# A change to a kernel

A Trainium2 kernel in raw Bass. Each change is traced through the code before it is run; then its result is given, and at the end why.

## The inputs

From the reference program:

~~~python
kernel_name = 'mk_gnn_preln_d2_gnn_r8_1e8d78'
~~~

The reference program's inputs, by name, type and shape:

~~~text
x: float32 [3750, 256]
src: int32 [120000]
dst: int32 [120000]
edge_type_8: int32 [120000]
L0_gnn_conv_weights: float32 [8, 4, 256, 64]
L0_gnn_attn_l: float32 [8, 4, 64]
L0_gnn_attn_r: float32 [8, 4, 64]
L0_gnn_h_bias: float32 [256]
L1_gnn_basis: float32 [4, 256, 256]
L1_gnn_comp: float32 [8, 4]
L1_gnn_loop_w: float32 [256, 256]
L1_gnn_h_bias: float32 [256]
L1_gnn_ln_gamma: float32 [256]
L1_gnn_ln_beta: float32 [256]
~~~

## The kernel

This version passes the check below. Parts that the changes do not touch are left out, as marked.

~~~python
from contextlib import ExitStack
import concourse.bass as bass
import numpy as np
from concourse import mybir
N, E, D, NREL, NH, HD = 3750, 120000, 256, 8, 4, 64
NB = 30
TAIL = N - (NB - 1) * 128
PAIRS = (E + NB * 255) // 256
CH = 2 * PAIRS
G = 32
GROUPS = [(k, min(G, CH - k)) for k in range(0, CH, G)]
KT = -(-CH // 128)
ER, EC = 125, 960
EP = E + 128
ROW0 = D + NH
FAR = 1048576.0
NEG = -1e30
CUT = 1e31
BIG = float(2.0**100)
# ... lines 20 to 23 left out
class Queue:
    def __init__(self, sem, lag=0):
        self.items, self.sem, self.n, self.lag = [], sem, 0, lag
    def __call__(self, fn, *waits):
        if self.lag and self.n >= self.lag:
            waits = (*waits, (self.sem, self.n + 1 - self.lag))
        self.n += 1
        self.items.append((fn, waits, (self.sem, 1)))
        return (self.sem, self.n)
    def quiet(self, fn, *waits):
        self.items.append((fn, waits, None))
    def dma(self, stream, fn, *waits):
        stream[1] += 16
        self.items.append((fn, waits, (stream[0], 16)))
        return (stream[0], stream[1])
    def last(self):
        return (self.sem, self.n)
    def play(self, eng):
        seen = {}
        for fn, waits, inc in self.items:
            for w in waits:
                if w is not None and seen.get(w[0].num, 0) < w[1]:
                    eng.wait_ge(w[0], w[1])
                    seen[w[0].num] = w[1]
            ins = fn(eng)
            if inc is not None:
                ins.then_inc(inc[0], inc[1])
def program(nc, x, src, dst, et, w0, al, ar, hb0, basis, comp, loopw, hb1, gam, bet, out):
    tab0 = nc.dram_tensor("tab0", [NB * 128 * NREL, ROW0], F32).ap()
    tab1 = nc.dram_tensor("tab1", [NB * 128 * NREL, D], F32).ap()
    w1d = nc.dram_tensor("w1d", [128, 18 * 256], F32).ap()
    sdst = nc.dram_tensor("sdst", [EP, 1], F32).ap()
# ... lines 56 to 61 stand in the diff
        def sb(name, shape, dt=F32):
            return ctx.enter_context(nc.sbuf_tensor(name, shape, dt))
        def sem(name):
            return ctx.enter_context(nc.semaphore(name))
        def stream(name):
            return [sem(name), 0]
        X = sb("X", [128, NB, D])
        ACC = sb("ACC", [128, NB * ROW0])
        Z = sb("Z", [128, 2 * G * ROW0])
        FE = Z[:, :].rearrange("p (s k f) -> p s k f", s=2, f=ROW0)
        ST = Z[:, 0:2 * NREL * ROW0].rearrange("p (s r f) -> p s r f", s=2, f=ROW0)
        z0 = 2 * NREL * ROW0
        W0 = Z[:, z0:z0 + 4096].rearrange("p (c n) -> p c n", c=2)
        BAS = Z[:, z0 + 4096:z0 + 6144].rearrange("p (c b o) -> p c b o", c=2, b=4)
        PRD = Z[:, z0 + 6144:z0 + 8192]
        ALR = Z[:, z0 + 8192:z0 + 12288].rearrange("p (a n) -> p a n", a=2)
# ... lines 78 to 93 stand in the diff
        ones = sb("ones", [128, 128])
        k9, n9 = GROUPS[-1]
        sel9 = sb("sel9", [128, 4 * n9])
        rows = sb("rows", [128, 4, D])
        cmp_ = sb("cmp", [128, 32])
        wel = sb("wel", [128, 2, 64])
        st6 = sb("st6", [128, NB, 6])
        mv = sb("mv", [128, NB, 2])
# ... lines 102 to 107 left out
        H0 = sb("H0", [128, 2, D])
        io30 = sb("io30", [128, NB])
        kid = sb("kid", [128, KT])
# ... lines 111 to 118 left out
        t830 = sb("t830", [128, KT, NB])
        bk = sb("bk", [128, KT])
        lo = sb("lo", [128, KT])
        off = sb("off", [128, KT])
        offi = sb("offi", [128, KT], I32)
        bkc = sb("bkc", [128, KT])
        bkt = sb("bkt", [KT, 128])
        b260 = sb("b260", [KT, 128], I32)
        b32 = sb("b32", [KT, 128], I32)
# ... lines 128 to 133 stand in the diff
        DTS = sb("DTS", [128, 128])
        QQ = sb("QQ", [128, 129])
        FW = sb("FW", [128, 128])
        BW = sb("BW", [128, 128])
        MX = sb("MX", [128, 128])
        ZR = sb("ZR", [128, 128])
        EX = sb("EX", [128, 128])
        PK = sb("PK", [128, 4])
# ... lines 142 to 148 stand in the diff
        CC = sb("CC", [128, 2])
        g4 = sb("g4", [1, 8, 4])
        gdl = sb("gdl", [1, 4])
        sp4 = sb("sp4", [1, 4])
        F4 = sb("F4", [128, 4])
        nxi = sb("nxi", [ER, 1], I32)
        nxt = sb("nxt", [ER, 1])
        vio = sb("vio", [1, 1])
        flag = sb("flag", [1, 1], I32)
        qi = TH[0:ER, :, :].rearrange("p k r -> p (k r)").bitcast(I32).rearrange("p (a q) -> p a q", a=2)
        qf_ = ERM[0:ER, 0:16, :].rearrange("p k r -> p (k r)").rearrange("p (a q) -> p a q", a=4)
        qc = sb("qc", [ER, 8])
        qn = sb("qn", [ER, 2], I32)
        qs = FW[0:ER, 0:60].rearrange("p (a n) -> p a n", a=2)
        PB = [ctx.enter_context(nc.psum_tensor(f"PB{i}", [128, 512], F32)) for i in range(8)]
        V, S, P = (Queue(sem(f"s_{n}"), lag=2) for n in ("dve", "act", "pool"))
# ... lines 165 to 170 stand in the diff
        def v(fn, *w):
            return V(fn, V.last(), *w)
        zx = V(lambda e: e.memset(X[:, NB - 1, :], 0.0))
        Y.dma(d_e, lambda e: e.dma_start(DN.bitcast(I32), dst.rearrange("(p c) -> p c", c=EC)))
        Y.dma(d_e, lambda e: e.dma_start(SN.bitcast(I32), src.rearrange("(p c) -> p c", c=EC)))
        zn = V(lambda e: e.memset(nxi[:, :], 1 << 20))
        Y.dma(d_e, lambda e: e.dma_start(nxi[0:ER - 1, :], dst[EC:E].rearrange("(p c) -> p c", c=EC)[:, 0:1]), zn)
        got_e = Y.dma(d_e, lambda e: e.dma_start(TN.bitcast(I32), et.rearrange("(p c) -> p c", c=EC)))
        full = (NB - 1) * 128
        Y.dma(d_x, lambda e: e.dma_start(X[:, 0:NB - 1, :], x[0:full, :].rearrange("(b p) f -> p b f", p=128)))
        got_x = Y.dma(d_x, lambda e: e.dma_start(X[0:TAIL, NB - 1, :], x[full:N, :]), zx)
        wv = w0.rearrange("r h (c p) d -> c p (r h) d", p=128)
        for c in range(2):
            S.dma(d_w, lambda e, c=c: e.dma_start(
                W0[:, c, :].rearrange("p (a d) -> p a d", d=HD), wv[c]))
        for a, t in enumerate((al, ar)):
            got_w = S.dma(d_w, lambda e, a=a, t=t: e.dma_start(
                ALR[:, a, :], t.rearrange("(o r) h d -> o (r h d)", o=1).to_broadcast([128, 2048])))
        for c in range(2):
            S.dma(d_m, lambda e, c=c: e.dma_start(
                BAS[:, c, :, :], basis.rearrange("b (c p) o -> c p b o", p=128)[c]))
        S.dma(d_m, lambda e: e.dma_start(
            cmp_[:, :], comp.rearrange("(o r) b -> o (r b)", o=1).to_broadcast([128, 32])))
        for i, t in enumerate((hb0, hb1, gam, bet)):
            got_m = S.dma(d_m, lambda e, i=i, t=t: e.dma_start(
                rows[:, i, :], t.rearrange("(o n) -> o n", o=1).to_broadcast([128, D])))
        P(lambda e: e.memset(ident[:, :], 0.0))
        P(lambda e: e.memset(sel[:, :, :], 0.0))
        P(lambda e: e.memset(ones[:, :], 1.0))
        P(lambda e: e.memset(zer[:, :], 0.0))
        P(lambda e: e.memset(QQ[:, :], 0.0))
        P(lambda e: e.memset(ACC[:, :], 0.0))
        P(lambda e: e.memset(gdl[:, :], -1.0))
        P(lambda e: e.memset(sp4[:, :], 0.0))
        P(lambda e: e.memset(cnp[:, :], 0.0))
        P(lambda e: e.iota(iob[:, :], [[1, 128]], base=0, channel_multiplier=0,
                           allow_small_or_imprecise_dtypes=True))
        P(lambda e: e.iota(io30[:, :], [[1, NB]], base=0, channel_multiplier=0,
                           allow_small_or_imprecise_dtypes=True))
        c1 = P(lambda e: e.iota(kid[:, :], [[128, KT]], base=0, channel_multiplier=1,
                                allow_small_or_imprecise_dtypes=True))
        P(lambda e: e.affine_select(out=ident[:, :], in_=ident[:, :], compare_op=ALU.not_equal, fill=1.0,
                                    base=0, pattern=[[-1, 128]], channel_multiplier=1), c1)
        consts = P(lambda e: e.affine_select(
# ... lines 215 to 220 stand in the diff
        def norm_scale(after):
            v(lambda e: e.tensor_scalar(ve[:, :], mv[:, :, 1], 1e-5, None, ALU.add), after)
            a = S(lambda e: e.activation(sd[:, :], ve[:, :], ACT.Sqrt), V.last())
            V(lambda e: e.reciprocal(rs[:, :], sd[:, :]), a)
            return v(lambda e: e.scalar_tensor_tensor(nmr[:, :], mv[:, :, 0], -1.0, rs[:, :], ALU.mult, ALU.mult))
        for b in range(NB):
            V(lambda e, b=b: e.bn_stats(st6[:, b, :], X[:, b, :]), got_x if b else got_x)
            v(lambda e, b=b: e.bn_aggr(mv[:, b, :], st6[:, b, :]))
        norm0 = norm_scale(None)
        for a in range(2):
            for c in range(2):
                v(lambda e, a=a, c=c: e.tensor_tensor(PRD, W0[:, c, :], ALR[:, a, :], ALU.mult), got_w)
                got_wel = v(lambda e, a=a, c=c: e.tensor_reduce(
                    wel[:, c, 32 * a:32 * a + 32], PRD.rearrange("p (n d) -> p n d", d=HD), AX, ALU.add))
# ... lines 235 to 237 left out
        def sort_if_needed(e):
            di, dr = qi[:, 1, 0:1], qi[:, 0, 0:ER]
            drf, eq, tree, lower = (qf_[:, i, :] for i in range(4))
            dcf, tot, rank, cnt, new, key, last, pos = (qc[:, i:i + 1] for i in range(8))
# ... lines 242 to 251 left out
            def total(link, to):
                w = 64
                while w:
# ... lines 255 to 257 left out
            def piece(i, second):
                link, done = chain(q_c[second], i * (28 if second else 26))
                e.dma_start(di, dst[bass.ds(i * ER, ER)].rearrange("(p o) -> p o", o=1)).then_inc(q_l[second], 16)
                e.dma_start(dr, dst[bass.ds(i * ER, ER)].rearrange("(o q) -> o q", o=1).to_broadcast([ER, ER]))\
                    .then_inc(q_l[second], 16)
                if second:
                    e.dma_start(key, okey[bass.ds(i * ER, ER)].rearrange("(p o) -> p o", o=1)).then_inc(q_l[second], 16)
                hold(q_l[second], (i + 1) * (48 if second else 32))
                e.indirect_dma_start(cnt, None, place, bass.IndirectOffsetOnAxis(ap=di, axis=0)).then_inc(q_g[second], 16)
# ... lines 267 to 281 left out
                if second:
                    link(e.tensor_tensor(pos, cnt, rank, ALU.add))
                    link(e.tensor_copy(qn[:, 1:2], pos))
                    at = bass.IndirectOffsetOnAxis(ap=qn[:, 1:2], axis=0)
                    e.indirect_dma_start(sdst, at, dcf, None).then_inc(q_p[second], 16)
                    e.indirect_dma_start(skey, at, key, None).then_inc(q_p[second], 16)
# ... lines 288 to 290 left out
            with e.If(e.value_load(flag[0:1, 0:1], min_val=0, max_val=E) > 0):
# ... lines 292 to 312 left out
                e.dma_start(eq[:, 0:ER], rtot.rearrange("(o q) -> o q", o=1).to_broadcast([ER, ER])).then_inc(q_0, 16)
# ... lines 314 to 323 left out
        state = {}
        def edge_steps():
# ... lines 326 to 352 left out
            v(lambda e: e.scalar_tensor_tensor(nbf[:, :], stt[:, 1:NB + 1], 255.0, stt[:, 0:NB], ALU.add, ALU.subtract))
# ... lines 354 to 357 left out
            v(lambda e: e.tensor_tensor(bse[:, :], inc[:, :], nch[:, :], ALU.subtract))
            v(lambda e: e.scalar_tensor_tensor(bse[:, :], bse[:, :], -128.0, stt[:, 0:NB], ALU.mult, ALU.add))
            yield
            kb = kid[:, :].unsqueeze(2).to_broadcast([128, KT, NB])
            def over(t):
                return t[:, :].unsqueeze(1).to_broadcast([128, KT, NB])
            v(lambda e: e.tensor_tensor(t830[:, :, :], over(inc), kb, ALU.is_le))
            v(lambda e: e.tensor_reduce(bk[:, :], t830[:, :, :], AX, ALU.add))
            v(lambda e: e.tensor_tensor(t830[:, :, :], over(io30),
                                        bk[:, :].unsqueeze(2).to_broadcast([128, KT, NB]), ALU.is_equal))
            v(lambda e: e.tensor_tensor(t830[:, :, :], t830[:, :, :], over(bse), ALU.mult))
            v(lambda e: e.tensor_reduce(off[:, :], t830[:, :, :], AX, ALU.add))
            v(lambda e: e.scalar_tensor_tensor(off[:, :], kid[:, :], 128.0, off[:, :], ALU.mult, ALU.add))
            v(lambda e: e.tensor_scalar(off[:, :], off[:, :], float(E), None, ALU.min))
            o = v(lambda e: e.tensor_copy(offi[:, :], off[:, :]))
            v(lambda e: e.tensor_scalar(lo[:, :], bk[:, :], 128.0, None, ALU.mult))
            b_ = v(lambda e: e.tensor_scalar(bkc[:, :], bk[:, :], float(NB - 1), None, ALU.min))
            m = T(lambda e: e.transpose(PB[5][0:KT, 256:384], bkc[:, :], ident[:, :]), b_, consts, state["free5"])
            V(lambda e: e.tensor_copy(bkt[:, :], PB[5][0:KT, 256:384]), m)
            v(lambda e: e.tensor_scalar(b260[:, :], bkt[:, :], float(ROW0), None, ALU.mult))
            state["blocks"] = v(lambda e: e.tensor_scalar(b32[:, :], bkt[:, :], 32.0, None, ALU.mult))
            state["free5"] = V.last()
            yield
            P.quiet(sort_if_needed, state["flag"], stored_d, stored_k)
            for t in range(KT):
                at = bass.IndirectOffsetOnAxis(ap=offi[:, t:t + 1], axis=0)
                P.dma(d_off, lambda e, t=t, at=at: e.indirect_dma_start(TD[:, t, :], None, sdst, at), o, stored_d)
                got = P.dma(d_off, lambda e, t=t, at=at: e.indirect_dma_start(TK[:, t, :], None, skey, at), o, stored_k)
            for _ in range(4):
# ... lines 387 to 392 stand in the diff
                V(lambda e, t=t: e.tensor_copy(DL[:, 128 * t:128 * t + 128], PB[5][:, 256:384]), m1, m2)
                state["free5"] = V(lambda e, t=t: e.tensor_copy(KI[:, 128 * t:128 * t + 128], PB[5][:, 384:512]), m2)
                yield
            state["edges"] = V.last()
        def w1_steps():
            for c in range(2):
                for r in range(NREL):
                    o = PRD[:, 256 * r:256 * r + 256]
                    V(lambda e, c=c, r=r, o=o: e.tensor_scalar(o, BAS[:, c, 0, :], cmp_[:, 4 * r:4 * r + 1], None, ALU.mult),
                      got_m, got_wel, state.get("w1"))
                    for b in range(1, 4):
                        last = v(lambda e, c=c, r=r, b=b, o=o: e.scalar_tensor_tensor(
                            o, BAS[:, c, b, :], cmp_[:, 4 * r + b:4 * r + b + 1], o, ALU.mult, ALU.add))
                    yield
                state["w1"] = Y.dma(d_w1, lambda e, c=c: e.dma_start(w1d[:, 2304 * c:2304 * c + 2048], PRD), last)
        for c in range(2):
            Y.dma(d_w1, lambda e, c=c: e.dma_start(w1d[:, 2304 * c + 2048:2304 * c + 2304],
                                                   loopw.rearrange("(c p) o -> c p o", p=128)[c]))
        def table(layer, wts, got_wts, normed, side=()):
            side = list(side)
            width = ROW0 if layer == 0 else D
            dst_tab = (tab0, tab1)[layer].rearrange("(b p r) f -> b p r f", p=128, r=NREL)
            tr, cp, hh, free, done = {}, {}, {}, {}, {}
            def head(b):
                s = b % 2
                hh[b] = S(lambda e: e.activation(H[:, s, :], X[:, b, :], ACT.Relu, bias=nmr[:, b:b + 1],
                                                 scale=rs[:, b:b + 1]),
                          normed(b), tr.get(b - 2), done.get(b - 2))
                for c in range(2):
                    tr[b] = T(lambda e, c=c: e.transpose(PB[6 + s][:, 128 * c:128 * c + 128],
                                                         H[:, s, 128 * c:128 * c + 128], ident[:, :]),
                              hh[b], consts, cp.get(b - 2))
                cp[b] = V(lambda e: e.tensor_copy(HT[:, s, :], PB[6 + s][:, 0:256]), tr[b], free.get(("mm", b - 2)))
            def body(b):
# ... lines 427 to 435 left out
                for c in range(2):
                    m = T(lambda e, c=c: e.matmul(PB[4][:, 0:n], HT[:, s, 128 * c:128 * c + 128],
                                                  wel[:, c, :] if layer == 0 else wts[:, c, 2048:2304],
                                                  start=(c == 0), stop=(c == 1)), got_wel, free.get((4, b - 1)))
                free[("mm", b)] = m
                for j in range(4):
                    q = (V, V, S, S)[j]
                    o = ST[:, s, 2 * j:2 * j + 2, 0:D]
                    i = PB[j][:, :].rearrange("p (r f) -> p r f", r=2)
                    if q is V:
                        free[(j, b)] = q(lambda e, o=o, i=i: e.tensor_copy(o, i), ms[j], stored.get(b - 2))
                    else:
                        free[(j, b)] = q(lambda e, o=o, i=i: e.activation(o, i, ACT.Copy), ms[j], stored.get(b - 2))
                if layer == 0:
                    V(lambda e: e.tensor_copy(ST[:, s, :, D:ROW0], PB[4][:, 0:32].rearrange("p (r h) -> p r h", h=4)), m)
                    ev = V(lambda e: e.tensor_copy(ERB[:, 32 * b:32 * b + 32], PB[4][:, 32:64]), m)
                    free[(4, b)] = ev
                else:
                    a = ACC[:, ROW0 * b:ROW0 * b + D]
                    V(lambda e: e.tensor_tensor(a, PB[4][:, 0:D], H[:, s, :], ALU.add), m, hh[b])
                    free[(4, b)] = V.last()
                    done[b] = v(lambda e: e.tensor_tensor(a, a, rows[:, 1, :], ALU.add))
                stored[b] = Y.dma(d_tab[s], lambda e: e.dma_start(
                    dst_tab[b], ST[:, s, :, 0:width]), free[(3, b)], V.last())
            stored = {}
            head(0)
            for b in range(NB):
                if b + 1 < NB:
                    head(b + 1)
                body(b)
                if b >= 1:
                    for g in side:
                        next(g, None)
            for g in side:
                for _ in g:
                    pass
# ... lines 472 to 656 stand in the diff
            V(lambda e, b=b, s=s: e.tensor_scalar(dn4[:, s, :], ACC[:, ROW0 * b + D:ROW0 * (b + 1)], 1e-30, None, ALU.max), V.last())
            v(lambda e, s=s: e.reciprocal(rc4[:, s, :], dn4[:, s, :]))
            v(lambda e, a=a, s=s: e.tensor_tensor(H0[:, s, :].rearrange("p (h d) -> p h d", h=4), a,
                                                  rc4[:, s, :].unsqueeze(2).to_broadcast([128, 4, HD]), ALU.mult))
            v(lambda e, s=s: e.tensor_tensor(H0[:, s, :], H0[:, s, :], rows[:, 0, :], ALU.add), got_m)
            v(lambda e, b=b, s=s: e.tensor_tensor(X[:, b, :], X[:, b, :], H0[:, s, :], ALU.add))
            v(lambda e, b=b: e.bn_stats(st6[:, b, :], X[:, b, :]))
            v(lambda e, b=b: e.bn_aggr(mv[:, b, :], st6[:, b, :]))
# ... lines 665 to 678 stand in the diff
            V(lambda e, b=b, a=a: e.bn_stats(st6[:, b, :], a), u)
            v(lambda e, b=b: e.bn_aggr(mv[:, b, :], st6[:, b, :]))
        norm2 = norm_scale(V.last())
        for b in range(NB):
            a = ACC[:, ROW0 * b:ROW0 * b + D]
            u = S(lambda e, a=a, b=b: e.activation(a, a, ACT.Identity, bias=nmr[:, b:b + 1], scale=rs[:, b:b + 1]), norm2)
            w = P(lambda e, b=b: e.tensor_tensor(X[:, b, :], X[:, b, :], rows[:, 3, :], ALU.add), norm1, act_done, V.last(), got_m)
            V(lambda e, a=a: e.tensor_tensor(a, a, rows[:, 2, :], ALU.mult), u)
            o = v(lambda e, a=a, b=b: e.tensor_tensor(X[:, b, :], X[:, b, :], a, ALU.add), w)
            if b % 5 == 4 and b < NB - 1:
                Y.dma(d_out, lambda e, b=b: e.dma_start(
                    out[(b - 4) * 128:(b + 1) * 128, :].rearrange("(b p) f -> p b f", p=128), X[:, b - 4:b + 1, :]), o)
        Y.dma(d_out, lambda e: e.dma_start(out[25 * 128:full, :].rearrange("(b p) f -> p b f", p=128), X[:, 25:NB - 1, :]), o)
        Y.dma(d_out, lambda e: e.dma_start(out[full:N, :], X[0:TAIL, NB - 1, :]), o)
        Y.quiet(lambda e: e.wait_ge(d_out[0], d_out[1]))
        ctx.enter_context(nc.allow_non_contiguous_dma(reason="columns of at most 125 words"))
        block = ctx.enter_context(nc.Block())
        @block.sync
        def _(eng):
            Y.play(eng)
        @block.gpsimd
        def _(eng):
            P.play(eng)
        @block.vector
        def _(eng):
            V.play(eng)
        @block.scalar
        def _(eng):
            S.play(eng)
        @block.tensor
        def _(eng):
            T.play(eng)
# ... lines 711 to 725 left out
~~~

## The check

Each version is built for the chip and then run in the instruction-level simulator with its race detector on. The run must end, and the outputs must be finite and agree with the reference within bounds. A version can fail by a data race, a semaphore race, a deadlock, NaN or inf, wrong values, a read of memory that it has not written, or a refusal by the build. The simulator fills memory that was never written with NaN and refuses most reads of bytes that still belong to an earlier tile. The race detector takes semaphore waits and drains, with what follows from them, as order. Queue order serves between TensorE's matmuls and transposes, except in the row-tile case below; on another engine it does not order a compute instruction's write after an earlier compute instruction's read, whatever the distance. It also counts as data races, when nothing orders them, two engines on one PSUM bank and 32-partition quadrant, reads included; two matmuls from different row tiles of one tiling mode into one bank and quadrant; and two Pool instructions in which different Q7 cores both read or both write the same 16 partitions, the cores being counted from each operand's start partition. A wait on an engine's compute instruction covers its earlier compute instructions. Most reads of SBUF or PSUM bytes last written under another tensor's name are refused, padding included.

## Change 1, to the kernel above

~~~diff
--- before.py
+++ after.py
@@ -56,6 +56,7 @@
     skey = nc.dram_tensor("skey", [EP, 1], F32).ap()
     okey = nc.dram_tensor("okey", [E], F32).ap()
     place = nc.dram_tensor("place", [N, 1], F32).ap()
+    dlt = nc.dram_tensor("dlt", [KT * 128, 128], BF16).ap()
     rtot = nc.dram_tensor("rtot", [ER], F32).ap()
     ctx = ExitStack()
     with ctx:
@@ -78,16 +79,19 @@
         W1 = Z[:, z0:z0 + 18 * 256].rearrange("p (c n) -> p c n", c=2)
         OHZ = sb("OHZ", [128, 2 * G * 128])
         OH = OHZ[:, :].rearrange("p (s k d) -> p s k d", s=2, d=128)
+        DLB = OHZ[:, G * 128:].bitcast(BF16).rearrange("p (s k e) -> p s k e", s=2, e=128)
         DN, SN, TN, KN, JN = (OHZ[0:ER, EC * i:EC * (i + 1)] for i in range(5))
         TK = OHZ[:, 4800:5824].rearrange("p (t e) -> p t e", e=128)
         TL = OHZ[:, 5824:6848].rearrange("p (t e) -> p t e", e=128)
         H = OHZ[:, 6848:7360].rearrange("p (s f) -> p s f", s=2)
         HT = OHZ[:, 7360:7872].rearrange("p (s f) -> p s f", s=2)
-        ERB = sb("ERB", [128, NB * 32])
+        ERB = Z[:, z0 + 8192:z0 + 8192 + NB * 32]
+        ERR = Z[:, z0 + 9216:z0 + 9216 + NB * 32]
+        ER3 = sb("ER3", [128, 3, NB * 32], BF16)
+        idb = sb("idb", [128, 128], BF16)
         DL = sb("DL", [128, KT * 128], BF16)
         KI = sb("KI", [128, KT * 128], I32)
         TD = sb("TD", [128, KT, 128])
-        OHT = sb("OHT", [128, 2, 512])
         iob = sb("iob", [128, 128])
         ident = sb("ident", [128, 128])
         sel = sb("sel", [128, 4, 128])
@@ -128,6 +132,7 @@
         ki7 = sb("ki7", [128, G], I32)
         TH = sb("TH", [128, G, NREL])
         ERM = sb("ERM", [128, G, 32])
+        TLB = ERM[:, 0:16, :].rearrange("p k r -> p (k r)").bitcast(BF16).rearrange("p (t e) -> p t e", e=128)
         ERS = sb("ERS", [128, G * 4])
         EV = sb("EV", [128, G * 4])
         E2 = sb("E2", [128, G * 4])
@@ -142,7 +147,7 @@
         RV = sb("RV", [1, 4, 128])
         cont = sb("cont", [1, 128])
         sing = sb("sing", [1, 128])
-        gate = sb("gate", [1, 128])
+        MK = sb("MK", [1, 4, 128])
         sf = sb("sf", [1, 128])
         tb = sb("tb", [1, 128])
         CF = sb("CF", [1, 2, 128])
@@ -165,6 +170,8 @@
         T, Y = (Queue(sem(f"s_{n}")) for n in ("pe", "sp"))
         d_e, d_x, d_w, d_m = (stream(f"d_{n}") for n in ("edges", "x", "weights", "misc"))
         d_key, d_dst, d_off, d_w1 = (stream(f"d_{n}") for n in ("key", "dst", "off", "w1"))
+        d_dlt = stream("d_dlt")
+        d_dlb = [stream("d_dlb0"), stream("d_dlb1")]
         d_tab = [stream("d_tab0"), stream("d_tab1")]
         d_fe = [stream("d_fe0"), stream("d_fe1")]
         d_out = stream("d_out")
@@ -215,6 +222,7 @@
             out=sel[:, :, :].rearrange("p q (h k) -> p q h k", k=32),
             in_=sel[:, :, :].rearrange("p q (h k) -> p q h k", k=32), compare_op=ALU.not_equal, fill=1.0,
             base=0, pattern=[[-32, 4], [0, 4], [-1, 32]], channel_multiplier=1), c1)
+        V(lambda e: e.tensor_copy(idb[:, :], ident[:, :]), consts)
         V(lambda e: e.tensor_copy(
             sel9[:, :].rearrange("p (h k) -> p h k", h=4),
             sel[:, (k9 // 32) % 4, :].rearrange("p (h k) -> p h k", k=32)[:, :, 0:n9]), consts)
@@ -387,6 +395,8 @@
                 yield
             loc = V(lambda e: e.tensor_tensor(TL[:, :, :], TD[:, :, :],
                                               lo[:, :].unsqueeze(2).to_broadcast([128, KT, 128]), ALU.subtract), got)
+            cl = v(lambda e: e.tensor_copy(TLB[:, :, :], TL[:, :, :]))
+            state["dlt"] = Y.dma(d_dlt, lambda e: e.dma_start(dlt.rearrange("(t p) e -> p t e", p=128), TLB[:, :, :]), cl)
             for t in range(KT):
                 m1 = T(lambda e, t=t: e.transpose(PB[5][:, 256:384], TL[:, t, :], ident[:, :]), loc, state["free5"])
                 m2 = T(lambda e, t=t: e.transpose(PB[5][:, 384:512], TK[:, t, :], ident[:, :]), got, state["free5"])
@@ -472,185 +482,276 @@
             return [stored[NB - 2], stored[NB - 1]], T.last(), S.last()
         state["free5"] = None
         stored, pe_done, act_done = table(0, W0, got_w, lambda b: norm0, [edge_steps(), w1_steps()])
-        ready0 = [*stored, pe_done, act_done, state["w1"], state["edges"], V.last(), (d_key[0], d_key[1]), (d_dst[0], d_dst[1])]
-        def fetch(g, tab, width, waits):
+        for i in range(3):
+            v(lambda e, i=i: e.tensor_copy(ER3[:, i, :], (ERB, ERR, ERR)[i]))
+            if i < 2:
+                v(lambda e, i=i: e.tensor_tensor(ERR, (ERB, ERR)[i], ER3[:, i, :], ALU.subtract))
+        ready0 = [*stored, pe_done, act_done, state["w1"], state["edges"], state["dlt"], V.last(), (d_key[0], d_key[1]), (d_dst[0], d_dst[1])]
+        NG = len(GROUPS)
+        summed = {}
+        def fetch(g, tab, width, *waits):
             k0, n = GROUPS[g]
             for k in range(n):
                 at = bass.IndirectOffsetOnAxis(ap=KI[:, k0 + k:k0 + k + 1], axis=0)
                 t = P.dma(d_fe[g % 2], lambda e, k=k, at=at: e.indirect_dma_start(
-                    FE[:, g % 2, k, 0:width], None, tab, at), *waits)
+                    FE[:, g % 2, k, 0:width], None, tab, at), summed.get((g - 2, k // 8)), *waits)
             return t
-        def onehot(g, *waits):
+        pair_free = [None, None]
+        def block_at(e, table_, k, top):
+            return e.value_load(table_[k // 128:k // 128 + 1, k % 128:k % 128 + 1], min_val=0, max_val=top)
+        def pairs(g, first, end, width, slot, ready):
             k0, n = GROUPS[g]
-            return V(lambda e: e.tensor_tensor(
-                OH[:, g % 2, 0:n, :], DL[:, k0:k0 + n].unsqueeze(2).to_broadcast([128, n, 128]),
-                iob[:, :].unsqueeze(1).to_broadcast([128, n, 128]), ALU.is_equal), *waits)
-        pair_free = [None, None]
-        def gather_sums(g, width, ready):
-            k0, n = GROUPS[g]
-            regs = {}
+            regs, wait = {}, None
             def load(e):
-                for q in range(n // 2):
-                    k = k0 + 2 * q
-                    regs[q] = e.value_load(b260[k // 128:k // 128 + 1, k % 128:k % 128 + 1],
-                                           min_val=0, max_val=(NB - 1) * ROW0)
+                for q in range(first, end):
+                    regs[q] = block_at(e, b260, k0 + 2 * q, (NB - 1) * ROW0)
+            def add(q, m):
+                p = PB[6 + q % 2][:, 0:width]
+                def go(e):
+                    a = ACC[:, bass.ds(regs[q], width)]
+                    return e.tensor_tensor(a, a, p, ALU.add)
+                pair_free[q % 2] = v(go, m)
             V.quiet(load)
-            for q in range(n // 2):
-                p = PB[6 + q % 2][:, 0:width]
+            for q in range(first, end):
                 for i in range(2):
                     k = 2 * q + i
-                    m = T(lambda e, p=p, k=k, i=i: e.matmul(p, OH[:, g % 2, k, :], FE[:, g % 2, k, 0:width],
-                                                            start=(i == 0), stop=(i == 1)),
-                          ready(k), pair_free[q % 2])
-                def add(e, q=q, p=p):
-                    a = ACC[:, bass.ds(regs[q], width)]
-                    return e.tensor_tensor(a, a, p, ALU.add)
-                pair_free[q % 2] = v(add, m)
-            return m
-        sums = {}
-        psT = [None, None]
-        erfree = [None]
-        prev = {"exps": None, "rows": None, "w": None}
-        def attend(g, fetched):
+                    m = T(lambda e, q=q, k=k, i=i: e.matmul(PB[6 + q % 2][:, 0:width], OH[:, slot, k, :],
+                                                            FE[:, g % 2, k, 0:width], start=(i == 0), stop=(i == 1)),
+                          *ready(k), pair_free[q % 2])
+                summed[g, q // 4] = m
+                if wait:
+                    add(*wait)
+                wait = (q, m)
+                yield
+            if wait:
+                add(*wait)
+                yield
+        ps_oh, ps_er = [None, None], None
+        dlb, oht, ohs, scaled, er_done = {}, {}, {}, {}, {}
+        row_free, et_free, cf_free = None, None, None
+        def load_targets(g, *waits):
             k0, n = GROUPS[g]
-            R, s = 4 * n, g % 2
-            oh = onehot(g, sums.get(g - 2), *(ready0 if g == 0 else ()))
-            for q in range(n // 4):
-                for i in range(4):
-                    t = T(lambda e, q=q, i=i: e.transpose(PB[q % 2][:, 128 * i:128 * i + 128], OH[:, s, 4 * q + i, :], ident[:, :]),
-                          oh, psT[q % 2])
-                a = S(lambda e, q=q: e.activation(OHT[:, q % 2, :], PB[q % 2][:, :], ACT.Copy), t, state.get(("oht", q % 2)))
-                psT[q % 2] = a
-                for i in range(0, 4, 2):
-                    k = k0 + 4 * q + i
-                    reg = {}
-                    def load(e, k=k, reg=reg):
-                        reg[0] = e.value_load(b32[k // 128:k // 128 + 1, k % 128:k % 128 + 1],
-                                              min_val=0, max_val=(NB - 1) * 32)
-                    T.quiet(load)
-                    for j in range(2):
-                        kk = 4 * q + i + j
-                        m = T(lambda e, q=q, i=i, j=j, kk=kk, reg=reg: e.matmul(
-                            PB[2 + kk // 16][:, 32 * (kk % 16):32 * (kk % 16) + 32],
-                            OHT[:, q % 2, 128 * (i + j):128 * (i + j) + 128], ERB[:, bass.ds(reg[0], 32)],
-                            start=True, stop=True), a, erfree[0])
-                state[("oht", q % 2)] = m
-            V(lambda e: e.tensor_scalar(ki7[:, 0:n], KI[:, k0:k0 + n], 7, None, ALU.bitwise_and))
+            dlb[g] = Y.dma(d_dlb[g % 2], lambda e: e.dma_start(
+                DLB[:, g % 2, 0:n, :].rearrange("p k e -> p (k e)"),
+                dlt[k0:k0 + n, :].rearrange("(o k) e -> o (k e)", o=1).to_broadcast([128, n * 128])), *waits)
+        def turned(g):
+            n = GROUPS[g][1]
+            d = DLB[:, g % 2, 0:n, :].rearrange("p k e -> p (k e)")
+            oht[g] = V(lambda e: e.tensor_scalar(d, d, kid[:, 0:1], None, ALU.is_equal), dlb[g])
+        def target_scores(g):
+            k0, n = GROUPS[g]
+            for q in range(n // 2):
+                reg = {}
+                T.quiet(lambda e, q=q, reg=reg: reg.update({0: block_at(e, b32, k0 + 2 * q, (NB - 1) * 32)}))
+                for k in (2 * q, 2 * q + 1):
+                    for i in range(3):
+                        m = T(lambda e, k=k, i=i, reg=reg: e.matmul(
+                            PB[2 + k // 16][:, 32 * (k % 16):32 * (k % 16) + 32], DLB[:, g % 2, k, :],
+                            ER3[:, i, bass.ds(reg[0], 32)], start=(i == 0), stop=(i == 2)), oht[g], ps_er)
+                er_done[g, q // 8] = m
+                yield
+        def onehots(g, c):
+            n = GROUPS[g][1]
+            w = min(8, n - c)
+            i = c // 8 % 2
+            p = PB[i][:, :].bitcast(BF16)[:, 0:128 * w]
+            for k in range(w):
+                t = T(lambda e, k=k: e.transpose(p[:, 128 * k:128 * k + 128], DLB[:, g % 2, c + k, :], idb[:, :]),
+                      oht[g], ps_oh[i])
+            ps_oh[i] = S(lambda e: e.activation(OH[:, 0, c:c + w, :].rearrange("p k d -> p (k d)"), p, ACT.Copy), t)
+            for k in range(c, c + w):
+                ohs[g, k] = ps_oh[i]
+            return t
+        def types(g):
+            nonlocal ps_er
+            k0, n = GROUPS[g]
+            V(lambda e: e.tensor_scalar(ki7[:, 0:n], KI[:, k0:k0 + n], 7, None, ALU.bitwise_and), V.last())
             v(lambda e: e.tensor_tensor(TH[:, 0:n, :], ki7[:, 0:n].unsqueeze(2).to_broadcast([128, n, NREL]),
                                         iob[:, 0:NREL].unsqueeze(1).to_broadcast([128, n, NREL]), ALU.is_equal))
             for c in range(0, n, 16):
                 w = min(16, n - c)
-                last = V(lambda e, c=c, w=w: e.tensor_tensor(
+                ps_er = v(lambda e, c=c, w=w: e.tensor_tensor(
                     ERM[:, c:c + w, :].rearrange("p k (r h) -> p (k r) h", h=4),
                     PB[2 + c // 16][:, 0:32 * w].rearrange("p (a h) -> p a h", h=4),
                     TH[:, c:c + w, :].rearrange("p k r -> p (k r)").unsqueeze(2).to_broadcast([128, w * NREL, 4]),
-                    ALU.mult), m, V.last())
-            erfree[0] = last
-            v(lambda e: e.tensor_reduce(ERS[:, 0:R].rearrange("p (k h) -> p k h", h=4),
+                    ALU.mult), er_done[g, c // 16])
+            v(lambda e: e.tensor_reduce(ERS[:, 0:4 * n].rearrange("p (k h) -> p k h", h=4),
                                         ERM[:, 0:n, :].rearrange("p k (r h) -> p k h r", h=4), AX, ALU.add))
+        def head_rows(n):
+            return (lambda t: t.rearrange("p (h k) -> p h k", h=4),
+                    lambda t: t.rearrange("p (h k) -> p h k", h=4)[:, :, 0],
+                    lambda t: t.rearrange("p (h k) -> p h k", h=4)[:, :, n - 1])
+        c0, cgv, g0, m0, fz, fe, fm, s0 = (g4[:, i, :] for i in range(8))
+        def targets(g):
+            nonlocal et_free, row_free
+            k0, n = GROUPS[g]
+            R = 4 * n
+            hk, first, final = head_rows(n)
+            sl = sel[:, (k0 // 32) % 4, :] if n == G else sel9[:, :]
+            d = T(lambda e: e.matmul(PB[4][0:R, 128:256], sl, TD[:, k0 // 128, :], start=True, stop=True), et_free)
+            et_free = V(lambda e: e.tensor_scalar(DTS[0:R, :], PB[4][0:R, 128:256], BIG, None, ALU.mult), d, V.last())
+            v(lambda e: e.tensor_tensor(QQ[0:R, 1:128], DTS[0:R, 0:127], DTS[0:R, 1:128], ALU.subtract))
+            pk = V(lambda e: e.tensor_copy(PK[0:R, 2:4], DTS[0:R, 0:128:127]))
+            for i in (2, 3):
+                t = T(lambda e, i=i: e.transpose(PB[5][0:1, 128 * i:128 * i + R], PK[0:R, i:i + 1], ident[0:R, 0:R]),
+                      pk, row_free)
+            yield
+            row_free = V(lambda e: e.tensor_copy(
+                RV[:, 2:4, 0:R], PB[5][0:1, 256:512].rearrange("p (a r) -> p a r", r=128)[:, :, 0:R]), t)
+            df, dl, co, si = RV[:, 2, 0:R], RV[:, 3, 0:R], cont[:, 0:R], sing[:, 0:R]
+            ga, gb, mf, mb = (MK[:, i, 0:R] for i in range(4))
+            v(lambda e: e.tensor_tensor(hk(co)[:, :, 1:n], hk(df)[:, :, 1:n], hk(dl)[:, :, 0:n - 1], ALU.is_equal))
+            V(lambda e: e.tensor_tensor(first(co), first(df), gdl[:, :], ALU.is_equal))
+            V(lambda e: e.tensor_tensor(si, df, dl, ALU.is_equal))
+            V(lambda e: e.memset(final(gb), -CUT))
+            yield
+            v(lambda e: e.tensor_copy(gdl[:, :], final(dl)))
+            V(lambda e: e.tensor_tensor(ga, co, si, ALU.mult))
+            V(lambda e: e.tensor_tensor(hk(gb)[:, :, 0:n - 1], hk(si)[:, :, 0:n - 1], hk(co)[:, :, 1:n], ALU.mult))
+            V(lambda e: e.tensor_scalar(ga, ga, 1.0, CUT, ALU.subtract, ALU.mult))
+            V(lambda e: e.tensor_scalar(hk(gb)[:, :, 0:n - 1], hk(gb)[:, :, 0:n - 1], 1.0, CUT, ALU.subtract, ALU.mult))
+            yield
+            V(lambda e: e.tensor_scalar(mf, co, 1.0, CUT, ALU.subtract, ALU.mult))
+            V(lambda e: e.tensor_copy(s0, first(ga)))
+            V(lambda e: e.tensor_copy(c0, first(mf)))
+            V(lambda e: e.memset(first(ga), -CUT))
+            v(lambda e: e.tensor_copy(hk(mb)[:, :, 0:n - 1], hk(mf)[:, :, 1:n]))
+            V(lambda e: e.memset(final(CF[:, 1, 0:R]), -CUT), cf_free)
+        def attend(g, fetched):
+            nonlocal et_free, row_free, cf_free
+            k0, n = GROUPS[g]
+            R, s = 4 * n, g % 2
+            hk, first, final = head_rows(n)
             v(lambda e: e.tensor_tensor(EV[:, 0:R].rearrange("p (h k) -> p k h", h=4), FE[:, s, 0:n, D:ROW0],
                                         ERS[:, 0:R].rearrange("p (k h) -> p k h", h=4), ALU.add), fetched)
             ev = v(lambda e: e.scalar_tensor_tensor(E2[:, 0:R], EV[:, 0:R], 0.2, EV[:, 0:R], ALU.mult, ALU.max))
-            m = T(lambda e: e.transpose(PB[4][0:R, 0:128], E2[:, 0:R], ident[:, :]), ev, prev["w"])
-            sl = sel[:, (k0 // 32) % 4, :] if n == G else sel9[:, :]
-            d = T(lambda e: e.matmul(PB[4][0:R, 128:256], sl, TD[:, k0 // 128, :], start=True, stop=True))
-            et_ = PB[4][0:R, 0:128]
-            V(lambda e: e.tensor_scalar(DTS[0:R, :], PB[4][0:R, 128:256], BIG, None, ALU.mult), d)
-            v(lambda e: e.tensor_tensor(QQ[0:R, 1:128], DTS[0:R, 0:127], DTS[0:R, 1:128], ALU.subtract))
+            m = T(lambda e: e.transpose(PB[4][0:R, 0:128], E2[:, 0:R], ident[:, :]), ev, et_free)
+            et_, etr = PB[4][0:R, 0:128], PB[4][0:R, 127::-1]
             qf, qb = QQ[0:R, 0:128], QQ[0:R, 128:0:-1]
-            etr = PB[4][0:R, 127::-1]
-            v(lambda e: e.tensor_tensor_scan(FW[0:R, :], qf, et_, NEG, ALU.add, ALU.max))
+            v(lambda e: e.tensor_tensor(cgv, c0, sp4[:, :], ALU.add))
+            V(lambda e: e.tensor_tensor(g0, s0, sp4[:, :], ALU.add))
+            yield
+            v(lambda e: e.tensor_tensor_scan(FW[0:R, :], qf, et_, NEG, ALU.add, ALU.max), m)
             V(lambda e: e.tensor_tensor_scan(BW[0:R, 127::-1], qb, etr, NEG, ALU.add, ALU.max))
-            V(lambda e: e.tensor_copy(PK[0:R, 2:4], DTS[0:R, 0:128:127]))
             v(lambda e: e.tensor_copy(PK[0:R, 0:1], FW[0:R, 127:128]))
             pk = v(lambda e: e.tensor_copy(PK[0:R, 1:2], BW[0:R, 0:1]))
-            for i in range(4):
+            for i in range(2):
                 t = T(lambda e, i=i: e.transpose(PB[5][0:1, 128 * i:128 * i + R], PK[0:R, i:i + 1], ident[0:R, 0:R]),
-                      pk, prev["rows"])
-            prev["rows"] = V(lambda e: e.tensor_copy(
-                RV[:, :, 0:R], PB[5][0:1, :].rearrange("p (a r) -> p a r", r=128)[:, :, 0:R]), t)
-            def hk(t):
-                return t.rearrange("p (h k) -> p h k", h=4)
-            L, B, df, dl = (RV[:, i, 0:R] for i in range(4))
-            co, si, ga = cont[:, 0:R], sing[:, 0:R], gate[:, 0:R]
+                      pk, row_free)
+            yield
+            row_free = V(lambda e: e.tensor_copy(
+                RV[:, 0:2, 0:R], PB[5][0:1, 0:256].rearrange("p (a r) -> p a r", r=128)[:, :, 0:R]), t)
+            L, B = RV[:, 0, 0:R], RV[:, 1, 0:R]
+            ga, gb, mf, mb = (MK[:, i, 0:R] for i in range(4))
             Fr, Br = CF[:, 0, 0:R], CF[:, 1, 0:R]
-            def first(t):
-                return hk(t)[:, :, 0]
-            def final(t):
-                return hk(t)[:, :, n - 1]
-            c0, cgv, g0, m0, fz, fe, fm = (g4[:, i, :] for i in range(7))
-            v(lambda e: e.tensor_tensor(hk(co)[:, :, 1:n], hk(df)[:, :, 1:n], hk(dl)[:, :, 0:n - 1], ALU.is_equal))
-            V(lambda e: e.tensor_tensor(first(co), first(df), gdl[:, :], ALU.is_equal))
-            v(lambda e: e.tensor_tensor(si, df, dl, ALU.is_equal))
-            v(lambda e: e.tensor_tensor(ga, co, si, ALU.mult))
-            v(lambda e: e.tensor_scalar(ga, ga, 1.0, CUT, ALU.subtract, ALU.mult))
-            v(lambda e: e.tensor_scalar(c0, first(co), 1.0, CUT, ALU.subtract, ALU.mult))
-            v(lambda e: e.tensor_tensor(cgv, c0, sp4[:, :], ALU.add))
-            v(lambda e: e.tensor_tensor(g0, first(ga), sp4[:, :], ALU.add))
             v(lambda e: e.tensor_tensor(first(L), first(L), g0, ALU.max))
-            v(lambda e: e.memset(first(ga), -CUT))
+            V(lambda e: e.tensor_tensor_scan(tb[:, R - 1::-1] if R == 128 else tb[:, 0:R][:, ::-1],
+                                             gb[:, ::-1], B[:, ::-1], NEG, ALU.add, ALU.max))
             v(lambda e: e.tensor_tensor_scan(sf[:, 0:R], ga, L, NEG, ALU.add, ALU.max))
-            V(lambda e: e.tensor_scalar(Fr, co, 1.0, CUT, ALU.subtract, ALU.mult))
-            V(lambda e: e.memset(Br, -CUT))
-            v(lambda e: e.tensor_copy(hk(Br)[:, :, 0:n - 1], hk(Fr)[:, :, 1:n]))
-            v(lambda e: e.tensor_tensor(hk(Fr)[:, :, 1:n], hk(Fr)[:, :, 1:n], hk(sf[:, 0:R])[:, :, 0:n - 1], ALU.add))
-            v(lambda e: e.tensor_copy(first(Fr), cgv))
-            V(lambda e: e.tensor_tensor(hk(ga)[:, :, 0:n - 1], hk(si)[:, :, 0:n - 1], hk(co)[:, :, 1:n], ALU.mult))
-            v(lambda e: e.memset(final(ga), 0.0))
-            v(lambda e: e.tensor_scalar(ga, ga, 1.0, CUT, ALU.subtract, ALU.mult))
-            v(lambda e: e.tensor_tensor_scan(tb[:, R - 1::-1] if R == 128 else tb[:, 0:R][:, ::-1], ga[:, ::-1], B[:, ::-1], NEG, ALU.add, ALU.max))
-            cf = v(lambda e: e.tensor_tensor(hk(Br)[:, :, 0:n - 1], hk(Br)[:, :, 0:n - 1], hk(tb[:, 0:R])[:, :, 1:n], ALU.add))
-            v(lambda e: e.tensor_tensor(m0, cgv, first(tb[:, 0:R]), ALU.max))
-            v(lambda e: e.tensor_tensor(fz, cgv, m0, ALU.subtract))
-            z = v(lambda e: e.tensor_tensor(fz, fz, first(co), ALU.mult))
-            V(lambda e: e.tensor_copy(sp4[:, :], final(sf[:, 0:R])))
-            V(lambda e: e.tensor_copy(gdl[:, :], final(dl)))
+            V(lambda e: e.tensor_tensor(hk(Br)[:, :, 0:n - 1], hk(mb)[:, :, 0:n - 1], hk(tb[:, 0:R])[:, :, 1:n], ALU.add))
+            V(lambda e: e.tensor_copy(first(Fr), cgv))
+            cf = V(lambda e: e.tensor_tensor(hk(Fr)[:, :, 1:n], hk(mf)[:, :, 1:n], hk(sf[:, 0:R])[:, :, 0:n - 1], ALU.add))
             for i in range(2):
                 t = T(lambda e, i=i: e.matmul(PB[4][0:R, 256 + i:257 + i], CF[:, i, 0:R], ones[0:1, 0:1], start=True, stop=True), cf)
-            V(lambda e: e.tensor_copy(CC[0:R, :], PB[4][0:R, 256:258]), t)
+            cf_free = t
+            V(lambda e: e.tensor_tensor(m0, cgv, first(tb[:, 0:R]), ALU.max))
+            V(lambda e: e.tensor_copy(sp4[:, :], final(sf[:, 0:R])))
+            v(lambda e: e.tensor_tensor(fz, cgv, m0, ALU.subtract))
+            z = v(lambda e: e.tensor_tensor(fz, fz, first(cont[:, 0:R]), ALU.mult))
+            yield
+            v(lambda e: e.tensor_copy(CC[0:R, :], PB[4][0:R, 256:258]), t)
             v(lambda e: e.tensor_tensor_scan(FW[0:R, :], qf, et_, CC[0:R, 0:1], ALU.add, ALU.max))
             V(lambda e: e.tensor_tensor_scan(BW[0:R, 127::-1], qb, etr, CC[0:R, 1:2], ALU.add, ALU.max))
             v(lambda e: e.tensor_tensor(MX[0:R, :], FW[0:R, :], BW[0:R, :], ALU.max))
             z2 = v(lambda e: e.tensor_tensor(ZR[0:R, :], et_, MX[0:R, :], ALU.subtract))
             fx = S(lambda e: e.activation(fe, fz, ACT.Exp), z)
-            xr = S(lambda e: e.activation(EX[0:R, :], ZR[0:R, :], ACT.Exp), z2, prev["w"])
+            xr = S(lambda e: e.activation(EX[0:R, :], ZR[0:R, :], ACT.Exp), z2)
             wt = T(lambda e: e.transpose(PB[4][:, 256:256 + R], EX[0:R, :], ident[0:R, 0:R]), xr)
             if g:
                 u = V(lambda e: e.tensor_scalar(fm, fe, 1.0, None, ALU.subtract), fx)
-                t = T(lambda e: e.matmul(PB[4][:, 400:404], OH[0:1, s, 0, :], fm, start=True, stop=True), u)
-                V(lambda e: e.tensor_scalar(F4[:, :], PB[4][:, 400:404], 1.0, None, ALU.add), t)
-                reg = {}
-                def load(e, k=k0, reg=reg):
-                    reg[0] = e.value_load(b260[k // 128:k // 128 + 1, k % 128:k % 128 + 1],
-                                          min_val=0, max_val=(NB - 1) * ROW0)
-                    reg[1] = e.snap(reg[0] + D, min_val=D, max_val=(NB - 1) * ROW0 + D)
-                V.quiet(load)
-                def scale(e, reg=reg):
-                    a = ACC[:, bass.ds(reg[0], D)].rearrange("p (h d) -> p h d", h=4)
-                    return e.tensor_tensor(a, a, F4[:, :].unsqueeze(2).to_broadcast([128, 4, HD]), ALU.mult)
-                def scale4(e, reg=reg):
-                    a = ACC[:, bass.ds(reg[1], 4)]
-                    return e.tensor_tensor(a, a, F4[:, :], ALU.mult)
-                v(scale)
-                V(scale4)
-            V(lambda e: e.tensor_copy(FE[:, s, 0:n, D:ROW0], PB[4][:, 256:256 + R].rearrange("p (h k) -> p k h", h=4)), wt)
-            prev["w"] = V.last()
-            cuts = [(c, min(8, n - c)) for c in range(0, n, 8)]
-            scaled = {}
-            for c, w in cuts:
-                f = FE[:, s, c:c + w, 0:D].rearrange("p k (h d) -> p k h d", h=4)
-                tok = V(lambda e, c=c, w=w, f=f: e.tensor_tensor(
-                    f, f, FE[:, s, c:c + w, D:ROW0].unsqueeze(3).to_broadcast([128, w, 4, HD]), ALU.mult), prev["w"])
-                for k in range(c, c + w):
-                    scaled[k] = tok
-            sums[g] = gather_sums(g, ROW0, lambda k: scaled[k])
-        NG = len(GROUPS)
-        got = {0: fetch(0, tab0, ROW0, ready0)}
+                f = T(lambda e: e.matmul(PB[4][:, 400:404], OH[0:1, 0, 0, :], fm, start=True, stop=True), u, ohs[g, 0])
+            yield
+            if g:
+                v(lambda e: e.tensor_scalar(F4[:, :], PB[4][:, 400:404], 1.0, None, ALU.add), f)
+            et_free = v(lambda e: e.tensor_copy(
+                FE[:, s, 0:n, D:ROW0], PB[4][:, 256:256 + R].rearrange("p (h k) -> p k h", h=4)), wt)
+        def scale_rows(g, c):
+            s, w = g % 2, min(8, GROUPS[g][1] - c)
+            f = FE[:, s, c:c + w, 0:D].rearrange("p k (h d) -> p k h d", h=4)
+            t = V(lambda e: e.tensor_tensor(
+                f, f, FE[:, s, c:c + w, D:ROW0].unsqueeze(3).to_broadcast([128, w, 4, HD]), ALU.mult), et_free)
+            for k in range(c, c + w):
+                scaled[g, k] = t
+        def rescale(g):
+            k0 = GROUPS[g][0]
+            reg = {}
+            def load(e):
+                reg[0] = block_at(e, b260, k0, (NB - 1) * ROW0)
+                reg[1] = e.snap(reg[0] + D, min_val=D, max_val=(NB - 1) * ROW0 + D)
+            def scale(e):
+                a = ACC[:, bass.ds(reg[0], D)].rearrange("p (h d) -> p h d", h=4)
+                return e.tensor_tensor(a, a, F4[:, :].unsqueeze(2).to_broadcast([128, 4, HD]), ALU.mult)
+            def scale4(e):
+                a = ACC[:, bass.ds(reg[1], 4)]
+                return e.tensor_tensor(a, a, F4[:, :], ALU.mult)
+            V.quiet(load)
+            v(scale)
+            V(scale4)
+        def weighted(g, first, end):
+            yield from pairs(g, first, end, ROW0, 0, lambda k: (scaled[g, k], ohs[g, k]))
+        def between(g):
+            n = GROUPS[g][1]
+            if g + 1 < NG:
+                turned(g + 1)
+            t = onehots(g, 0)
+            yield
+            before = GROUPS[g - 1][1] if g else 0
+            for c in range(8, G, 8):
+                if c < before:
+                    yield from weighted(g - 1, c // 2, min(c + 8, before) // 2)
+                if c < n:
+                    t = onehots(g, c)
+                    yield
+            if g + 2 < NG:
+                load_targets(g + 2, t)
+            if 1 <= g < NG - 1:
+                got[g + 1] = fetch(g + 1, tab0, ROW0)
+            if g + 1 < NG:
+                yield from target_scores(g + 1)
+        def run(gen, steps=None):
+            while steps is None or steps > 0:
+                if next(gen, gen) is gen:
+                    return
+                if steps is not None:
+                    steps -= 1
+        got = {g: fetch(g, tab0, ROW0, *ready0) for g in range(2)}
+        for g in range(2):
+            load_targets(g, *ready0)
+        turned(0)
+        run(target_scores(0))
+        types(0)
+        run(targets(0))
         for g in range(NG):
+            n = GROUPS[g][1]
+            side = between(g)
+            for _ in attend(g, got[g]):
+                run(side, 5)
+            run(side)
+            scale_rows(g, 0)
+            if g:
+                rescale(g)
+            early = weighted(g, 0, min(8, n) // 2)
+            for c in range(8, n, 8):
+                scale_rows(g, c)
+                run(early, 1)
+            run(early)
             if g + 1 < NG:
-                got[g + 1] = fetch(g + 1, tab0, ROW0, [sums.get(g - 1)])
-            attend(g, got[g])
-        got_w1 = Y.dma(d_w1, lambda e: e.dma_start(W1.rearrange("p c n -> p (c n)"), w1d), sums[NG - 1], V.last(), state["w1"])
+                types(g + 1)
+                run(targets(g + 1))
+        last = GROUPS[NG - 1][1]
+        run(weighted(NG - 1, 4, last // 2))
+        end0 = T.last()
+        got_w1 = Y.dma(d_w1, lambda e: e.dma_start(W1.rearrange("p c n -> p (c n)"), w1d), end0, V.last(), state["w1"])
         for b in range(NB):
             s = b % 2
             a = ACC[:, ROW0 * b:ROW0 * b + D].rearrange("p (h d) -> p h d", h=4)
@@ -665,14 +766,20 @@
         norm1 = norm_scale(V.last())
         stored, pe_done, act_done = table(1, W1, got_w1, lambda b: norm1)
         ready1 = [*stored, pe_done, act_done, V.last()]
-        sums.clear()
-        got = {0: fetch(0, tab1, D, ready1)}
+        def onehot(g, *waits):
+            k0, n = GROUPS[g]
+            return V(lambda e: e.tensor_tensor(
+                OH[:, g % 2, 0:n, :], DL[:, k0:k0 + n].unsqueeze(2).to_broadcast([128, n, 128]),
+                iob[:, :].unsqueeze(1).to_broadcast([128, n, 128]), ALU.is_equal), *waits)
+        summed.clear()
+        got = {0: fetch(0, tab1, D, *ready1), 1: fetch(1, tab1, D, *ready1)}
+        ohc = {g: onehot(g, *ready1) for g in range(2)}
         for g in range(NG):
-            if g + 1 < NG:
-                got[g + 1] = fetch(g + 1, tab1, D, [sums.get(g - 1), *(ready1 if g == 0 else ())])
-            oh = onehot(g, sums.get(g - 2), *(ready1 if g < 2 else ()))
             T.quiet(lambda e: None, got[g])
-            sums[g] = gather_sums(g, D, lambda k, oh=oh: oh)
+            run(pairs(g, 0, GROUPS[g][1] // 2, D, g % 2, lambda k: (ohc[g],)))
+            if g + 2 < NG:
+                got[g + 2] = fetch(g + 2, tab1, D)
+                ohc[g + 2] = onehot(g + 2, T.last())
         for b in range(NB):
             a = ACC[:, ROW0 * b:ROW0 * b + D]
             u = S(lambda e, a=a: e.activation(a, a, ACT.Gelu), pair_free[0], pair_free[1])
~~~

### Trace

**Step 1. Inventory of the hunks.**
- DRAM `dlt` [1024,128] bf16 is added.
- `DLB` becomes a bf16 view of OHZ words 4096..8191. `ERB` moves into Z, where `ERR` is added. `ER3`, `idb` are new; `OHT` is gone.
- `TLB` is a bf16 view of ERM[:,0:16]. `MK` replaces `gate`.
- Streams `d_dlt`, `d_dlb0`, `d_dlb1` are added.
- `idb` is copied from `ident`.
- `TL` is cast to `TLB` and stored to `dlt`.
- The layer-0 loop is split into `pairs`, `load_targets`, `turned`, `target_scores`, `onehots`, `types`, `targets`, `attend`, `scale_rows`, `rescale`, `between`. Banks: 0/1 one-hots, 2/3 scores, 4 rows and weights, 5 packed rows, 6/7 sums.
- Layer 1 prefetches two groups ahead.

**Step 2. Sizes.** PAIRS = 127650//256 = 498, CH = 996, KT = 8, NG = 32, last group k0=992, n=4. SBUF removed: 3840+4096+512 = 8448 B. Added: 5760+256+2048 = 8064 B. The total shrinks. DLB needs 2·32·128 = 8192 bf16 = 4096 words, exactly OHZ's second half. TLB needs 1024 bf16 = 512 words = 16·32.

**Step 3. ERB inside Z.** z0 = 4160, so ERB is words 12352..13311 and ERR 13376..14335, both in ALR's range. Can an ERB write overtake an ALR read? The ERB copy waits on `m`, and that matmul waits `got_wel`, the Vector token right after the last ALR reader. PRD ends at z0+8192, so `w1_steps` misses it. FE slot 1 (8320..16639) covers both; `fetch(1)` takes `*ready0`, whose `V.last()` is formed after the three-way split. Split: ER3[0]=bf16(ERB), ERR=ERB−ER3[0], ER3[1]=bf16(ERR), ERR−=ER3[1], ER3[2]=bf16(ERR). That keeps about fp32 precision, and `v` orders each step.

**Step 4. TLB and dlt.** `cl` is a `v` after `loc`. Local targets 0..127 are exact in bf16; outside values stay outside. Row 128t+p of `dlt` is chunk 128t+p, matching `kid`. Could `types(0)` overwrite ERM while the store reads it? It waits `er_done`, then `oht[0]`, then `dlb[0]`, and that DMA waited `state["dlt"]` through ready0. The sort's use of ERM comes before `got` on Pool; its deciding lines are partly left out.

**Step 5. DLB slots.** `load_targets(0)` and `(1)` wait ready0, which covers TL, TK, H, HT users. `turned` compares in place with `kid[:, 0:1]`, fp32 per partition, giving DLB[d,k,e]. `load_targets(g+2, t)` waits the last transpose of group g; `target_scores(g)` sits earlier on TensorE and completes in order. Each `d_dlb` semaphore has one DMA in flight, issued after the former value was waited on and consumed.

**Step 6. Register load on TensorE.** `T.quiet` loads b32 before the first matmul of `target_scores(0)` waits `oht[0]`. Is b32's Vector write ordered? The edge transposes waited `loc`, a Vector token later than `state["blocks"]`. That closes it.

**Step 7. One-hots.** Eight transposes of 128 bf16 fill 2048 B, one bank; output dtype equals input dtype, runs are even and aligned, as the Trainium skill's PSUM page needs. ScalarE reads bf16 from PSUM, which is allowed, and writes fp32 OH. First trip: `ps_oh` is None, but `oht[0]` carries ready0. Middle trip, c=8: `weighted(g-1,4,8)` is recorded first, then `onehots(g,8)`; the activation waits its own transpose, whose completion covers those matmuls. c=0 was consumed by `early`. Last trip: w = 4, before = 32, so group 30 is still finished.

**Step 8. Scores.** Banks 2 and 3 are rewritten only after `ps_er`, the last `types` read. Each k's three matmuls finish before the next start, so a cleared bit loses no open sum. `er_done[g, q//8]` matches `c//16`; for n=4 key (31,0) exists.

**Step 9. Bank 4.** `d` waits `et_free`; `m` waits the DTS read. CF matmuls wait `cf`, after both scans. `wt` waits `xr` via `z2`, after all reads of `et_`. `f` waits `u` and `ohs[g,0]`; the first side step has recorded that key. The last Vector read becomes the next `et_free`. The removed `prev["w"]` wait on EX: `z2` follows the Vector read that waited the old `wt`, so EX is free.

**Step 10. Vector neighbours.** The lag makes item i wait for i−2. In `targets`: `ga` product, `gb` product, `ga` scaling: distance two. `gb` likewise. `mf`, `s0`, `c0`: `c0` reads `mf` two back; `memset(first(ga))` follows `s0` by two. `mb` is `v`. In `attend`: `tb`, `sf`, `Br` is distance two; Fr's middle reads `sf` three back. Final `gb` = −CUT equals the old (0−1)·CUT. mb's last column of each head is never read; final `Br` is memset.

**Step 11. Bank 5 and small rows.** Transposes 2,3 and 0,1 alternate with `row_free` copies. `gdl` is updated after its compare; `cont` lasts until `z`. For g=0, fz's later rewrite is ordered after `fx` through xr and wt. `cf_free` guards CF.

**Step 12. Sums.** `pairs` delays add(q) to after matmuls q+1; q+2 sees the fresh `pair_free`. Across calls, the generator ends with its last add. `rescale(g)` comes after `run(side)`, hence after all group g−1 sums and before group g's. Both scale ops touch disjoint columns and the next add is a `v`. The last call, `weighted(31, 4, 2)`, is empty.

**Step 13. FE reuse.** `fetch(g+1)` in `between(g)` waits `summed[g-1, k//8]`; those matmuls waited `scaled`, so Vector writes precede. Keys 0..3 are all recorded by then. Increments of `d_fe` follow the waits on older values.

**Step 14. Deadlock and closures.** Every token names an earlier-recorded item, so recording order is a valid order. `run` stops by the sentinel. Late lambdas bind loop variables by default or use per-call locals.

**Step 15. Layer 1.** W1 load waits `end0` and `V.last()`. Table 1 reuses H over DLB after norm1. `onehot(g+2, T.last())` and `fetch(g+2)` follow group g's matmuls; ready1 covers the first two.

**Step 16. Weighing.** No fault is found. The riskiest access is the in-place overwrite of OH slot 0 while group g−1 is still being summed; it is closed by the activation's wait on `t`, later on TensorE than those matmuls. Remaining doubt lies in size-changing bitcasts and unseen lines. The forecast is a pass.

Verdict before the run: it passes the check (chance of passing: 80 in 100).

### Result

The version passed the check.

## Why change 1 passed

A near version failed with a data race:

~~~text
RaceCondition: Single-core race (core 0)
READ(OHZ) without proper synchronization with prior op WRITE(OHZ) which is Activation instruction #288, but this READ is only synchronized with Activation instructions through #287.
Prior Instruction I-30044 : ACT Activation wait:S[s_act]>=275 out=[dt.float32@OHZ_set+3072:[[8192, 128], [1, 1024]]] in=[dt.bfloat16@PB1_set:[[1024, 128], [1, 1024]], 0, 1, 0] func=ActivationFunctionType.Copy  update:S[s_act]++1
[cut]
~~~

From that version to this one:

~~~diff
--- before.py
+++ after.py
@@ -518,5 +518,5 @@
                     m = T(lambda e, q=q, k=k, i=i: e.matmul(PB[6 + q % 2][:, 0:width], OH[:, slot, k, :],
                                                             FE[:, g % 2, k, 0:width], start=(i == 0), stop=(i == 1)),
-                          ready(k), pair_free[q % 2])
+                          *ready(k), pair_free[q % 2])
                 summed[g, q // 4] = m
                 if wait:
@@ -699,5 +699,5 @@
             V(scale4)
         def weighted(g, first, end):
-            yield from pairs(g, first, end, ROW0, 0, lambda k: scaled[g, k])
+            yield from pairs(g, first, end, ROW0, 0, lambda k: (scaled[g, k], ohs[g, k]))
         def between(g):
             n = GROUPS[g][1]
@@ -777,5 +777,5 @@
         for g in range(NG):
             T.quiet(lambda e: None, got[g])
-            run(pairs(g, 0, GROUPS[g][1] // 2, D, g % 2, lambda k: ohc[g]))
+            run(pairs(g, 0, GROUPS[g][1] // 2, D, g % 2, lambda k: (ohc[g],)))
             if g + 2 < NG:
                 got[g + 2] = fetch(g + 2, tab1, D)
~~~

The easiest place to break was a `pairs` matmul reading one-hots from `OH`, which now come from ScalarE's copy in `onehots`. In `weighted`, the wait on `scaled[g, k]` is a Vector token. It orders ScalarE only indirectly: `scale_rows` waits `et_free`, that copy waits `wt`, and `wt` waits `xr`.

For a middle full group, `between(g)` records `onehots(g, 0)` at step 1, then five `weighted` steps (four pairs and the last add) plus one `onehots` step for each of c=8, 16 and 24. The c=24 copy is therefore step 19. `attend` yields four times with `run(side, 5)`, so step 19 falls after the fourth yield, when `xr` is already recorded. The `scaled` chain stops one ScalarE instruction too early. Between two full groups the transposes of `onehots(g + 1, 8)` wait `ps_oh[1]`, this very copy, before `weighted(g, 12, 16)` reads it. Group 31 has n = 4 and records no such transposes, so `weighted(30, 12, 16)` is left uncovered.

The near version's message fits. The unsynchronised write starts at `OHZ_set+3072`, which is chunk 24 (3072/128), is 1024 elements long and comes from PB1. It is instruction #288, with the read ordered only through #287, likely `xr`. The message as cut does not name the reader, but the only waits that the repair adds are those of the `weighted` matmuls.

`lambda k: (scaled[g, k], ohs[g, k])`, unpacked by `*ready(k)`, adds the missing wait. That the read needs this wait is the message's rule. The Trainium skill likewise says engines synchronise only through semaphores. Chip behaviour is not run.

The trace in hindsight. The forecast was right, but the trace never closed the main risk. Steps 7 and 16 treat the overwrite of `OH` after earlier matmuls. The opposite order, the sums' read after ScalarE's write, is closed only for `f` in step 9. Step 13 cites only "those matmuls waited `scaled`", which the near version shows is not enough for the last eight one-hots of a full group when no later transposes wait on their copy, as with group 30.



Step 4 rested partly on left-out lines for the sort's use of `ERM`. The pass settles, for this build and simulator, step 16's doubt about the size-changing bitcasts.

To carry over. When an operand's producer moves to another engine, check that each consumer waits on that producer's own token, and count the interleaved generator steps to see whether an indirect chain really reaches the last producer.
